# A change to a kernel

A Trainium2 kernel in Tile. Each change is traced through the code before it is run; then its result is given, and at the end why.

## The inputs

From the reference program:

~~~python
kernel_name = 'mk_cond_seq_d4_seqx_r4_e9a80c'
~~~

The reference program's inputs, by name, type and shape:

~~~text
x: float32 [4, 512, 288]
cond_1152: float32 [4, 288]
L0_cond_w_adaln: float32 [288, 1728]
L0_cond_b_adaln: float32 [1728]
L0_cond_w_qkv: float32 [288, 864]
L0_cond_b_qkv: float32 [864]
L0_cond_w_proj: float32 [288, 288]
L0_cond_b_proj: float32 [288]
L0_cond_w_gate: float32 [288, 4]
L0_cond_w1: float32 [4, 288, 1152]
L0_cond_b1: float32 [4, 1152]
L0_cond_w2: float32 [4, 1152, 288]
L0_cond_b2: float32 [4, 288]
L1_cond_W_qkv: float32 [288, 864]
L1_cond_b_qkv: float32 [864]
L1_cond_W_proj: float32 [288, 288]
L1_cond_b_proj: float32 [288]
L1_cond_W_fc1: float32 [288, 1152]
L1_cond_b_fc1: float32 [1152]
L1_cond_W_fc2: float32 [1152, 288]
L1_cond_b_fc2: float32 [288]
L1_cond_W_ada: float32 [288, 1728]
L1_cond_b_ada: float32 [1728]
L2_cond_P: float32 [288, 64]
L2_cond_W: float32 [2016, 288]
L2_cond_b: float32 [2016]
L3_cond_ln1_w: float32 [288]
L3_cond_ln1_b: float32 [288]
L3_cond_wq: float32 [288, 288]
L3_cond_wk: float32 [288, 288]
L3_cond_wv: float32 [288, 288]
L3_cond_wo: float32 [288, 288]
L3_cond_wo_b: float32 [288]
L3_cond_ln2_w: float32 [288]
L3_cond_ln2_b: float32 [288]
L3_cond_fc1_w: float32 [288, 1152]
L3_cond_fc1_b: float32 [1152]
L3_cond_fc2_w: float32 [1152, 288]
L3_cond_fc2_b: float32 [288]
L3_cond_ada_w: float32 [288, 1728]
L3_cond_ada_b: float32 [1728]
~~~

## The kernel

This version passes the check below. Parts that the changes do not touch are left out, as marked.

~~~python
from contextlib import ExitStack
import concourse.bass as bass
import concourse.tile as tile
from concourse import mybir
from concourse.masks import make_identity
from concourse._compat import with_exitstack
F32 = mybir.dt.float32
I32 = mybir.dt.int32
AF = mybir.ActivationFunctionType
ALU = mybir.AluOpType
AX = mybir.AxisListType
PSUM = bass.MemoryType.PSUM
B, T, C = 4, 512, 288
P = 128
NT = T // P
KC, CP = 3, 96
MC, RR = 2, 32
CR = (MC + 1) * P
H, D, DP = 16, 18, 32
NG, GH = 4, 4
# ... lines 21 to 23 left out
NF = FF // P
FW = 3
E = 4
HB = B // 2
HT = HB * NT
# ... lines 29 to 34 left out
RK = 64
# ... lines 36 to 40 left out
def kernel_body(ctx: ExitStack, tc: tile.TileContext, a: dict, out: bass.AP):
    nc = tc.nc
    cst = ctx.enter_context(tc.tile_pool(name="cst", bufs=1))
    wt = ctx.enter_context(tc.tile_pool(name="wt", bufs=1))
    stream = ctx.enter_context(tc.tile_pool(name="stream", bufs=3))
    bgp = ctx.enter_context(tc.tile_pool(name="bgp", bufs=2))
# ... lines 47 to 52 left out
    def misc(name):
        return bank("de", name)
    last = [None]
    def mm(*args, **kwargs):
        ins = nc.tensor.matmul(*args, **kwargs).ins
        if last[0] is not None:
            ordered(ins, last[0])
        last[0] = ins
# ... lines 61 to 71 left out
    def beside_of(engine, instruction):
        if engine in taken:
            ordered(instruction.ins, taken[engine])
# ... lines 75 to 77 left out
    ident = cst.tile([P, P], F32, tag="ident", name="ident")
# ... lines 79 to 83 left out
    earlier = cst.tile([P, E, E], F32, tag="earlier", name="earlier")
# ... lines 85 to 89 left out
    nc.gpsimd.affine_select(
        out=upper,
        in_=upper,
        compare_op=ALU.is_gt,
        fill=0.0,
        base=0,
        pattern=[[1, P]],
        channel_multiplier=-1,
# ... lines 98 to 100 left out
    def counted(name, n, step, base=0, along=0):
# ... lines 102 to 109 left out
    tiles = counted("tiles", 2 * NS1 + 1, P)
# ... lines 111 to 163 left out
            beside_of("DVE", nc.vector.tensor_copy(turned, got.rearrange("p n k -> p k n")))
# ... lines 165 to 181 left out
    def attention_weights(l):
        w = {}
        w["qk"] = wt.tile([P, MC, 2 * NG * P], F32, tag="wqk", name=f"wqk{l}")
# ... lines 185 to 194 left out
        def qk():
# ... lines 196 to 223 left out
    def second_weights(l):
        b1 = wt.tile([P, NF], F32, tag="b1", name=f"b1_{l}", bufs=2)
        w2 = []
        def part(n):
            f = slice(n * FW, (n + 1) * FW)
            w2.append(wt.tile([P, W2R], F32, tag="w2", name=f"w2_{l}_{n}", bufs=FW))
# ... lines 230 to 239 left out
    dram = ctx.enter_context(tc.tile_pool(name="dram", bufs=1, space=bass.MemoryType.DRAM))
    by_rows = [(0, 1)]
    gates, shifts, scales = {}, {}, {}
    def modulation(l):
        queue = nc.gpsimd
        bias = wt.tile([P, MC + 1, 6], F32, tag="adab", name=f"adab{l}", bufs=2)
        mod = wt.tile([P, 4, MC + 1, B], F32, tag="mod", name=f"mod{l}", bufs=2)
        gate = wt.tile([B, 2, C], F32, tag="gate", name=f"gate{l}", bufs=2)
        for i in range(2):
            gates[l, i] = dram.tile([B, C], F32, tag=f"gate{l}_{i}", name=f"gates{l}_{i}")
            if (l, i) in by_rows:
                for kept, n in ((shifts, "shift"), (scales, "scale")):
                    kept[l, i] = dram.tile([B, C], F32, tag=f"{n}{l}_{i}", name=f"{n}s{l}_{i}")
        def half(i):
# ... lines 254 to 289 left out
            def gated():
                own = gate[:, i, :]
                beside_of("DVE", nc.vector.tensor_add(own, own, ps[0:B, 0:C]))
# ... lines 293 to 346 left out
        for kc in range(KC):
# ... lines 348 to 359 left out
    def moments(name, b, eps):
# ... lines 361 to 364 left out
        def step(t):
            beside_of("DVE", nc.vector.bn_stats(st[:, t, :], x[:, b * NT + t, :]))
            nc.vector.bn_aggr(mv[:, t, :], st[:, t, :])
            if t == NT - 1:
                nc.vector.tensor_scalar_add(ve, mv[:, :, 1], eps)
                ins = nc.gpsimd.tensor_tensor(rstd, ve, mhalf, ALU.pow)
                if name == "ln0_0_0":
                    beside_of("POOL", ins)
        return mv, rstd, [lambda t=t: step(t) for t in range(NT)]
    def standardized(l, i, b, eps):
# ... lines 375 to 377 left out
        def scaled(t):
            def one(o, i):
                beside_of(
                    "DVE",
                    nc.vector.tensor_scalar(
                        o, i, mv[:, t, 0:1], rstd[:, t : t + 1], ALU.subtract, ALU.mult
# ... lines 384 to 388 left out
    def at_once(normed):
        xn, steps = normed
        for step in steps:
            step()
        return xn
    def laid(xn, hT, l, i, b, mod):
        def evacuate(o, ps, kc):
            take(
                "ACT",
                nc.scalar.activation(
# ... lines 399 to 401 left out
                    bias=mod[:, 2 * i, kc, b : b + 1],
                    scale=mod[:, 2 * i + 1, kc, b : b + 1],
                ),
            )
        yield from transposed(xn, hT, f"ln{l}_{i}_{b}t", evacuate)
    def turned(name, pool=act):
        return pool.tile([P, MC + 1, T], F32, tag="hT", name=name)
    def spread(row, n):
        return row.unsqueeze(1).to_broadcast([1, n, row.shape[1]])
    def gate_of(l, i, b, pool=act, tag="g", bufs=2):
        g = pool.tile([P, C], F32, tag=tag, name=f"g{l}_{i}_{b}", bufs=bufs)
        row = gates[l, i][b : b + 1, :]
        beside_of("SP", nc.sync.dma_start(g, row.partition_broadcast(P)))
        return g
    pT = cst.tile([RK, C + 2], F32, tag="pT", name="pT")
    nc.sync.dma_start(pT[:, 0:C], a["pT"])
    nc.gpsimd.memset(pT[:, C : C + 2], 0.0)
    uT = cst.tile([2 * RK, C], F32, tag="uT", name="uT")
    back = cst.tile([RK, RK], F32, tag="back", name="back")
    ue = cst.tile([CP, B, KC, RK], F32, tag="ue", name="ue")
    ef = cst.tile([2 * RK, 2 * HB, RK], F32, tag="ef", name="ef")
    halves = [slice(h * RK, (h + 1) * RK) for h in range(2)]
    def reflector(n, k):
        v = bgp.tile([RK, C + 2], F32, tag="v", name=f"{n}_{k}", bufs=4)
        r = RK - 1 - k
        nc.sync.dma_start(v[0:r, 0 : C + 2 - k], spread(pT[r : r + 1, k : C + 2], r))
        return v
    def headed(k, v, n):
        beside_of("DVE", nc.vector.tensor_copy(v[0:n, 0:1], v[0:n, C - k : C - k + 1]))
        return v[0:n, C - k + 1 : C - k + 2]
    def dots(k, m, v, n):
        junk = bgp.tile([RK, C], F32, tag="junk", name=f"junk_{k}", bufs=1)
        w = small.tile([RK, 1], F32, tag="w", name=f"w_{k}")
        ins = nc.vector.tensor_tensor_reduce(
            out=junk[0:n, 0 : m.shape[1]],
# ... lines 437 to 440 left out
            op0=ALU.mult,
            op1=ALU.add,
# ... lines 443 to 445 left out
    def reflect(k, m, v, n):
        c = headed(k, v, n)
        w, _ = dots(k, m[0:n, k:C], v[0:n, 0 : C - k], n)
        w2 = small.tile([RK, 1], F32, tag="w2", name=f"w2_{k}")
        nc.vector.scalar_tensor_tensor(w2[0:n], w, -1.0, c, ALU.mult, ALU.mult)
        nc.vector.scalar_tensor_tensor(
            m[0:n, k:C], v[0:n, 0 : C - k], w2[0:n], m[0:n, k:C], ALU.mult, ALU.add
        )
    def reflections():
        nc.gpsimd.memset(back, 0.0)
        nc.gpsimd.affine_select(
            out=back,
            in_=back,
            compare_op=ALU.not_equal,
            fill=1.0,
            base=1 - RK,
            pattern=[[1, RK]],
            channel_multiplier=1,
        )
        ps = bank("de", "psback")
        nc.tensor.matmul(ps[0:RK, 0:C], lhsT=back, rhs=pT[:, 0:C], start=True, stop=True)
        nc.vector.tensor_copy(pT[:, 0:C], ps[0:RK, 0:C])
        for k in range(RK):
# ... lines 469 to 471 left out
            alpha, tail = pT[0:n, k : k + 1], pT[0:n, k + 1 : C]
            hd, c = pT[0:n, C : C + 1], pT[0:n, C + 1 : C + 2]
            n2, nrm, sgn = one("n2"), one("nrm"), one("sgn")
            rest, ins = dots(k, tail, tail, n)
            beside_of("DVE", ins)
            nc.vector.scalar_tensor_tensor(n2, alpha, alpha, rest, ALU.mult, ALU.add)
            nc.vector.tensor_scalar(sgn, alpha, 0.0, 2.0, ALU.is_ge, ALU.mult)
            in_turn("POOL", nc.gpsimd.tensor_tensor(nrm, n2, phalf[0:n], ALU.pow))
            yield
            sn, den, rden = one("sn"), one("den"), one("rden")
            beside_of("DVE", nc.vector.scalar_tensor_tensor(sn, sgn, -1.0, nrm, ALU.add, ALU.mult))
            nc.vector.tensor_add(hd, alpha, sn)
            nc.vector.tensor_mul(den, sn, hd)
            nc.vector.tensor_scalar_max(den, den, TINY)
            nc.vector.reciprocal(rden, den)
            nc.vector.scalar_tensor_tensor(c, rest, 0.0, rden, ALU.is_gt, ALU.mult)
            if n > 1:
                v = reflector("v", k)
                yield
                yield
                reflect(k, pT, v, n - 1)
    def subspace():
        nc.gpsimd.memset(uT[0:RK], 0.0)
        nc.gpsimd.tensor_copy(uT[0:RK, 0:RK], ident[0:RK, 0:RK])
        kept = dram.tile([RK, C + 2], F32, tag="kept", name="kept")
        nc.sync.dma_start(kept, pT)
        def loaded(k):
            v = bgp.tile([RK, C + 2], F32, tag="v", name=f"u_{k}", bufs=4)
            r = RK - 1 - k
            nc.sync.dma_start(v[:, 0 : C + 2 - k], kept[r : r + 1, k:].partition_broadcast(RK))
            return v
        ahead = [loaded(RK - n) for n in (1, 2, 3)]
        yield
        yield
        for k in range(RK - 1, -1, -1):
            v = ahead.pop(0)
            if k > 2:
                ahead.append(loaded(k - 3))
            reflect(k, uT, v, RK)
            yield
        nc.sync.dma_start(uT[RK : 2 * RK], uT[0:RK])
        yield
        yield
    def exponential():
        flat = dram.tile([B, RK * RK], F32, tag="flat", name="flat")
        parts, side = RK * RK // WR, 3
        bias = bgp.tile([side * RR, WR], F32, tag="rbias", name="rbias", bufs=1)
        nc.gpsimd.memset(bias, 0.0)
        for first in range(0, parts, side):
            ns = range(first, min(first + side, parts))
            pieces = []
            for q, n in enumerate(ns):
                piece = stream.tile([CP, KC, C], F32, tag="st", name=f"wr_{n}")
                nc.sync.dma_start(piece[:, :, 0:WR], a["wrot"][n])
                pieces.append(piece)
                to = bias[q * RR : q * RR + B]
                cols = slice(n * WR, (n + 1) * WR)
                nc.sync.dma_start(to, a["brot"][:, cols].partition_broadcast(B))
# ... lines 530 to 532 left out
            for kc in range(KC):
                for q in range(len(ns)):
                    nc.tensor.matmul(
                        ps[q * RR : (q + 1) * RR, 0:WR],
                        lhsT=siluT[:, kc, :],
                        rhs=pieces[q][:, kc, 0:WR],
                        start=(kc == 0),
                        stop=(kc == KC - 1),
                    )
            vs = bgp.tile([side * RR, WR], F32, tag="rv", name=f"rv_{first}", bufs=2)
            rows = slice(0, len(ns) * RR)
            nc.vector.tensor_add(vs[rows], ps[rows, 0:WR], bias[rows])
            for q, n in enumerate(ns):
                nc.sync.dma_start(flat[:, n * WR : (n + 1) * WR], vs[q * RR : q * RR + B])
            yield
        up = bgp.tile([2 * RK, HB, RK], F32, tag="m", name="up")
        for h, r in enumerate(halves):
            own = flat[h * HB : (h + 1) * HB, :]
            nc.sync.dma_start(up[r], own.rearrange("b (i j) -> i b j", j=RK))
# ... lines 552 to 554 left out
        def both(n):
            ps = [bank("de", f"{n}_{h}") for h in range(2)]
            return [t[r, :].rearrange("p (m j) -> p m j", j=RK) for t, r in zip(ps, halves)]
        def products(ps, n, left, right):
            for m in range(n):
                for h, r in enumerate(halves):
                    nc.tensor.matmul(
                        ps[h][:, m, :], lhsT=left(r, m), rhs=right(r, m), start=True, stop=True
                    )
        def turned_round(n, t):
            ps = both(n)
            products(ps, HB, lambda r, m: t[r, m, :], lambda r, m: ident[r, r])
            return ps
        ps = turned_round("psup", up)
        s = bgp.tile([2 * RK, HB, RK], F32, tag="s", name="skew", bufs=1)
        ns = bgp.tile([2 * RK, HB, RK], F32, tag="ns", name="nskew", bufs=1)
        for h, r in enumerate(halves):
            nc.vector.tensor_sub(s[r], up[r], ps[h][:, 0:HB, :])
        nc.vector.tensor_scalar_mul(ns, s, -(2.0**-NSQ))
# ... lines 574 to 576 left out
        for k in range(NTAYLOR, 1, -1):
            ps = both(f"pst_{k}")
            products(ps, HB, lambda r, n: ns[r, n, :], lambda r, n: m[r, n, :])
            m2 = bgp.tile([2 * RK, HB, RK], F32, tag="m", name=f"m_{k}")
            for h, r in enumerate(halves):
                nc.vector.scalar_tensor_tensor(
                    m2[r], ps[h][:, 0:HB, :], 1.0 / k, s[r], ALU.mult, ALU.add
# ... lines 584 to 586 left out
        ps = turned_round("psm", m)
        nc.vector.tensor_copy(ef[:, 0:HB, :], m)
        for h, r in enumerate(halves):
            nc.vector.tensor_copy(ef[r, HB : 2 * HB, :], ps[h][:, 0:HB, :])
        yield
        for k in range(NSQ):
            ps = both(f"pss_{k}")
            n = 2 * HB
            products(ps, n, lambda r, m: ef[r, (m + HB) % n, :], lambda r, m: ef[r, m, :])
            for h, r in enumerate(halves):
                nc.vector.scalar_tensor_tensor(
                    ef[r], ef[r], 2.0, ps[h][:, 0:n, :], ALU.mult, ALU.add
                )
            yield
    def rotation():
        yield from reflections()
        yield from subspace()
        for b in range(B):
            ps = bank("de", f"psue_{b}")
            for kc in range(KC):
                nc.tensor.matmul(
                    ps[0:CP, kc * RK : (kc + 1) * RK],
                    lhsT=uT[halves[b // HB], kc * CP : (kc + 1) * CP],
                    rhs=ef[halves[b // HB], b % HB, :],
                    start=True,
                    stop=True,
                )
            nc.vector.tensor_copy(
                ue[:, b, :, :],
                ps[0:CP, 0 : KC * RK].rearrange("p (k j) -> p k j", j=RK),
            )
            yield
    beside, aside = [rotation()], [exponential()]
    inside = [False]
    def tick(both=False):
        for works in (beside, aside)[: 1 + both]:
            while works and next(works[0], works) is works:
                works.pop(0)
    def attention(l, w, mod, eps, feed, ticks, hT=None, then=None, also=()):
        name = f"a{l}"
        groups = [(b, g) for b in range(B) for g in range(NG)]
        inside[0] = True
        with ExitStack() as es:
            pool = es.enter_context(tc.tile_pool(name=name, bufs=2))
            hTs, xns, vs, qks, raws, outs, gbs = {}, {}, {}, {}, {}, {}, {}
            dens, ps = {}, {}
            def activations(b):
                hTs[b] = turned(f"{name}hT{b}")
                yield from laid(xns.pop(b), hTs[b], l, 0, b, mod)
            def values(b, t0):
# ... lines 637 to 641 left out
                def product(n, c):
                    q = slice((t0 + n) * P, (t0 + n + 1) * P)
                    mm(
                        ps[n][:, 0:C],
                        lhsT=rows_of(hTs[b], c, n, q),
                        rhs=rows_of(w["v"], c, n, slice(0, C)),
# ... lines 648 to 663 left out
            def queries_and_keys(r):
                yield
                b, g = groups[r]
                ps = [bank("de", f"{name}psqk{r}_{s}") for s in range(2)]
                for s in range(2):
                    rows = slice(s * RR, (s + 1) * RR)
                    mm(
                        ps[s],
                        lhsT=w["qkr"][rows, g * P : (g + 1) * P],
                        rhs=hTs[b][rows, MC, :],
                        start=True,
                        stop=False,
                    )
                for s in range(2):
                    j = s * NG + g
                    for q in (slice(0, T // 2), slice(T // 2, T)):
                        for c in range(MC):
                            yield
                            mm(
                                ps[s][:, q],
                                lhsT=w["qk"][:, c, j * P : (j + 1) * P],
                                rhs=hTs[b][:, c, q],
                                start=False,
                                stop=(c == MC - 1 and q.stop == T),
                            )
                    t = pool.tile([P, T], F32, tag=f"qk{s}", name=f"{name}qk{r}_{s}", bufs=tags["qk0"])
                    nc.scalar.activation(t, ps[s], AF.Identity, bias=w["bqk"][:, j : j + 1])
                    qks[r, s] = t
            def heads_rows(i):
                return slice(i * DP, (i + 1) * DP)
            def row_max(r, t, i):
                m = maxima[r % 2].rearrange("p t (h d) -> p t h d", d=DP)
                ps = bank("sc", f"{name}m{r}_{t}_{i}")
                mm(
                    ps,
                    lhsT=qks[r, 0][heads_rows(i), t * P : (t + 1) * P],
                    rhs=qks[r, 1][heads_rows(i), :],
                    start=True,
                    stop=True,
                )
                take("DVE", nc.vector.tensor_reduce(m[:, t, i, D : D + 1], ps, AX.X, ALU.max))
            def weight(r, t, i):
                ps = bank("sc", f"{name}s{r}_{t}_{i}")
                mm(
# ... lines 708 to 724 left out
            def sums(r, t):
                b, g = groups[r]
                for i in range(GH):
                    mm(
                        av[i * DP : i * DP + D + 1, :],
                        lhsT=vs[b][:, t, g * GH + i, :],
                        rhs=ps.pop((r, t, i)),
# ... lines 732 to 738 left out
            def shift(r):
                ps = misc(f"{name}sh{r}")
                m = maxima[r % 2]
                for t in range(NT):
                    mm(
                        ps[:, t * P : (t + 1) * P],
                        lhsT=m[:, t, :],
                        rhs=ident,
# ... lines 747 to 751 left out
                take("DVE", nc.vector.tensor_sub(q, q, ps))
            def places(t, c, row, n):
                if c < MC:
                    return [(t[row : row + n, c * T : (c + 1) * T], slice(0, T))]
                return [
                    (
                        t[i * OR + row : i * OR + row + n, MC * T :],
                        slice(i * T // 2, (i + 1) * T // 2),
# ... lines 760 to 762 left out
            def collect(r):
                b, g = groups[r]
                raw = raws.pop(r)
# ... lines 766 to 776 left out
                for i, k, c, row in runs(g):
                    for j in range(k):
                        f = slice((i + j) * DP, (i + j) * DP + D)
                        for o, q in places(outs[b, "o"], c, row + j * D, D):
                            nc.gpsimd.dma_start(o, raw[f, q])
            def invert(r):
                b, g = groups[r]
                den = dens.pop(r)
                beside_of("DVE", nc.vector.reciprocal(den, den))
                one = pool.tile([GH, T], F32, tag="one", name=f"{name}one{r}", bufs=1)
# ... lines 787 to 791 left out
            def divide(b, c):
                o, r = outs[b, "o"], outs[b, "r"]
                rows, q = [slice(0, HC * D)], slice(c * T, (c + 1) * T)
                if c == MC:
                    n = (H - MC * HC) * D
                    rows, q = [slice(0, n), slice(OR, OR + n)], slice(MC * T, MC * T + T // 2)
                for i in rows:
                    beside_of("DVE", nc.vector.tensor_mul(o[i, q], o[i, q], r[i, q]))
            def biased(b):
                bg = pool.tile([P, C], F32, tag="bg", name=f"{name}bg{b}", bufs=1)
                def product():
                    beside_of("POOL", nc.gpsimd.tensor_mul(bg, gbs[b], w["bp"]))
                def added(t):
                    xt = x[:, b * NT + t, :]
                    beside_of("POOL", nc.gpsimd.tensor_add(xt, xt, bg))
# ... lines 807 to 966 left out
            drain(feed.second())
# ... lines 968 to 982 left out
    class Feed:
        pace, both = 1200, False
# ... lines 985 to 988 left out
        ahead = 3 * NF
# ... lines 990 to 993 left out
        def loads(self, l):
            w1, second = [], []
            self.weights = w1, second
            def first(n):
                w1.append(matrix(first_weights(l, n)))
# ... lines 999 to 1008 left out
        def went(self, columns):
            self.streamed += 0 if self.alone else columns
            if self.streamed >= self.pace:
                self.streamed -= self.pace
                tick(self.both)
        def hidden(self, chunks):
            ps = [bank("sc", f"{self.name}h{i}_{f}") for i, f in chunks]
            for r, (i, f) in enumerate(chunks):
                hT, w1 = self.its[i][0:2]
                mm(
                    ps[r][:, 0 : self.width],
                    lhsT=rows_of(w1[f // FW], MC, r, slice(f % FW * P, (f % FW + 1) * P)),
                    rhs=rows_of(hT, MC, r, slice(0, self.width)),
# ... lines 1022 to 1025 left out
            for r, (i, f) in enumerate(chunks):
                hT, w1, b1, _, func = self.its[i]
                for c in range(MC):
                    mm(
                        ps[r][:, 0 : self.width],
                        lhsT=w1[f // FW][:, c, f % FW * P : (f % FW + 1) * P],
                        rhs=hT[:, c, 0 : self.width],
# ... lines 1033 to 1045 left out
        def contraction(self, i):
            hm, w2 = self.hms.pop(i), self.its.pop(i)[3]
            for t in range(self.width // P):
                ps = bank("de", f"{self.name}o{i}_{t}")
                for f in range(NF):
                    mm(
# ... lines 1052 to 1074 left out
        def others(self, pool):
# ... lines 1076 to 1079 left out
            def run(n):
                while jobs and n > 0:
# ... lines 1082 to 1085 left out
                    if jobs[0][2] == 0:
                        jobs.pop(0)
            for k in range(0, len(chunks), 4):
# ... lines 1089 to 1091 left out
                            run(1)
                        self.its[i] = self.ready(i)
                        hm = pool.tile([P, NF, self.width], F32, tag="hm", name=f"{self.name}hm{i}")
                        self.hms[i] = [hm[:, n, :] for n in range(NF)]
                for _ in self.hidden(chunks[k : k + 4]):
                    self.breathe()
                for i, f in chunks[k : k + 4]:
                    if f == NF - 1:
                        jobs.append([i, self.contraction(i), tiles * NF])
                if jobs:
                    left = max(1, NF * (jobs[0][0] + 1) // 4 - k // 4)
                    run(-(-jobs[0][2] // left))
            run(len(chunks) * tiles)
    class Dense(Feed):
        pace = 1000
        def __init__(self, l, mod, eps, func, store):
            super().__init__(f"f{l}", B)
            self.l, self.mod = l, mod
            self.eps, self.func, self.store = eps, func, store
            self.b2 = wt.tile([P, C], F32, tag="b2", name=f"{self.name}b2", bufs=2)
            nc.sync.dma_start(self.b2, a[f"b2_{l}"].partition_broadcast(P))
            self.hTs, self.gbs = {}, {}
        def begin(self, b=0):
            self.xn, steps = standardized(self.l, 1, b, self.eps)
            return steps
        def activations(self, b=0):
            self.hTs[b] = turned(f"{self.name}hT{b}")
            yield from laid(self.xn, self.hTs[b], self.l, 1, b, self.mod)
        def ready(self, b):
# ... lines 1121 to 1124 left out
            return self.hTs.pop(b), w1, bias, lambda f: row_of(w2, f), self.func
        def event(self, b, f):
            if b + 1 < B and f == 2:
                for step in self.begin(b + 1):
                    step()
            if b + 1 < B and f == 5:
                yield from self.activations(b + 1)
        def contract(self, b, t, ps):
            tt = b * NT + t
            y = act.tile([P, C], F32, tag="gated", name=f"{self.name}r{b}_{t}", bufs=3)
            take("DVE", nc.vector.tensor_add(y, ps, self.b2))
# ... lines 1136 to 1142 left out
    class Experts(Feed):
        pace, both = 1500, True
# ... lines 1145 to 1148 left out
        ahead = 14
        def __init__(self, l, eps):
            super().__init__(f"e{l}", NF0 + NS1)
            self.l, self.eps = l, eps
            self.w1s, self.w2s, self.b2s, self.xss, self.hTs = {}, {}, {}, {}, {}
# ... lines 1154 to 1156 left out
            def kept(tag, shape):
                return dram.tile(shape, F32, tag=tag, name=tag)
            self.w1c = kept("w1c", [E * P * FW, W1R])
            self.w2c = a[f"w2_{l}"].rearrange("e p (n f) c -> (e p n) (f c)", f=FW)
            self.xm = [kept(f"xm{h}", [(h + 1) * HB * T, C]) for h in range(2)]
            self.eo = [kept(f"eo{h}", [n * SW, C]) for h, n in enumerate((NS, NS1))]
# ... lines 1163 to 1166 left out
            self.place, self.two = pair("place", [2, HT], I32), pair("two", [2, HT])
            self.wrow, self.token = pair("wrow", [NS1, FW], I32), pair("token", [2 * NS1], I32)
            self.erow = pair("erow", [NS1], I32)
            self.left = wt.tile([P, 5, E], F32, tag="left", name="left")
# ... lines 1171 to 1173 left out
        def loads(self, l):
            w1c = self.w1c.rearrange("(e p n) c -> e p n c", e=E, n=FW)
            got = [lambda: features(self.wg[:, :, 0:E], a["wgate"])]
            def copied(dst, src):
                got.append(lambda: nc.sync.dma_start(dst, src))
            for e in range(E):
                w1 = a[f"w1_{l}"][e].rearrange("n q k c -> q n k c")
                f = 0
                while f < MC * P:
                    n = min(P - f % P, CP - f % CP)
                    c = slice(f // P * FW * P, (f // P + 1) * FW * P)
                    copied(w1c[e, f % P : f % P + n, :, c], w1[f % CP : f % CP + n, :, f // CP, :])
                    f += n
                for r in range(P // RR):
                    c = slice(MC * FW * P, (MC + 1) * FW * P)
                    copied(w1c[e, r * RR : (r + 1) * RR, :, c], w1[CP - RR : CP, :, KC - 1, :])
# ... lines 1190 to 1194 left out
        def modulated(self, b):
# ... lines 1196 to 1200 left out
            def loaded():
                for n, kept in (("sh", shifts), ("sc", scales)):
                    t = (self.pool or act).tile(
                        [P, C],
                        F32,
                        tag="mrow" if self.pool else "gated",
                        name=f"{name}{n}",
                        bufs=2 if self.pool else 3,
                    )
                    row = kept[self.l, 1][b : b + 1, :]
                    beside_of("SP", nc.sync.dma_start(t, row.partition_broadcast(P)))
                    rows[n] = t
            def scaled(t):
                o, i = xm[:, t, 0:C], x[:, b * NT + t, :]
                beside_of(
                    "DVE",
                    nc.vector.scalar_tensor_tensor(
                        o, i, mv[:, t, 0:1], rows["sc"], ALU.subtract, ALU.mult
                    ),
                )
                nc.vector.scalar_tensor_tensor(
                    o, o, rstd[:, t : t + 1], rows["sh"], ALU.mult, ALU.add
                )
                if t == NT - 1:
                    h, q = b // HB, slice(b % HB * T, (b % HB + 1) * T)
                    for k in range(h, 2):
                        r = slice(h * HB * T + q.start, h * HB * T + q.stop)
                        to = self.xm[k][r, :].rearrange("(t p) c -> p t c", p=P)
                        beside_of("SP", nc.sync.dma_start(to, xm[:, :, 0:C]))
            return loaded, steps + [lambda t=t: scaled(t) for t in range(NT)]
# ... lines 1231 to 1275 left out
            take("DVE", nc.vector.tensor_copy(lT, ps[:, 0:P]))
# ... lines 1277 to 1283 left out
        def placed(self, h):
# ... lines 1285 to 1300 left out
            ahead = t3("aheads", [HT + 1, E])
# ... lines 1302 to 1320 left out
            left, g, la, lb, lk = [self.left[:, k, :] for k in range(5)]
# ... lines 1322 to 1369 left out
            ns, nf = (NF0, E - 1) if h == 0 else (NS1, 2 * E - 1)
# ... lines 1371 to 1408 left out
            inside = wide[:, n * (m + 1) : n * (2 * m + 1)].rearrange("p (n m) -> p n m", n=n)
# ... lines 1410 to 1420 left out
            for j in range(2):
                o = inside[:, j * HT : (j + 1) * HT, :]
                own = tokens[:, h * HT : (h + 1) * HT]
# ... lines 1424 to 1457 left out
                take("DVE", nc.vector.tensor_copy(self.listed, ps[:, 0:m]))
# ... lines 1459 to 1461 left out
                take("DVE", nc.vector.tensor_add(self.token[1][:, 0:k], ps[:, 0:k], rest))
# ... lines 1463 to 1473 left out
        def beside(self, r, jobs, pieces, spaced):
            if r == 10:
                loaded, steps = self.modulated(0)
                loaded()
                spaced(steps)
            if r == 13:
                loaded, steps = self.modulated(1)
# ... lines 1481 to 1503 left out
        def first_part(self, i, n):
            inside = i == 0 or i % 2 == 1 or n == 0
# ... lines 1506 to 1530 left out
        def activations(self, i=0):
            xs = self.xss.pop(i)
            hT = self.hTs[i] = turned(f"{self.name}hT{i}")
# ... lines 1534 to 1562 left out
        def contract(self, i, t, ps):
            y = act.tile([P, C], F32, tag="gated", name=f"{self.name}r{i}_{t}", bufs=3)
            take("ACT", nc.scalar.copy(y, ps))
            take("DVE", nc.vector.tensor_add(y, y, self.b2s[i]))
# ... lines 1567 to 1570 left out
            if t == SW // P - 1:
                self.w2s.pop(i)
                self.b2s.pop(i)
        def fetched(self, h, t):
            if t == 0:
                self.ys = self.scratch(f"{self.name}y{h}").rearrange("p (n j c) -> p n j c", j=2, c=C)
            for j in range(2):
                self.gathered(
                    self.ys[:, t % 2, j, :], self.eo[h], self.place[h][:, j, t : t + 1]
                )
            if t % NT == 0:
                self.gb[t // NT] = gate_of(self.l, 1, h * HB + t // NT)
        def combined(self, h, t):
            tt = h * HT + t
            y, c, g = self.ys[:, t % 2], self.two[h][:, :, t : t + 1], self.gb[t // NT]
            def weighted(j):
                ins = nc.vector.scalar_tensor_tensor(
                    y[:, j, :], y[:, j, :], c[:, j], g, ALU.mult, ALU.mult
                )
                in_turn("DVE", ins)
# ... lines 1591 to 1596 left out
        def breathe(self):
            self.since += 1
            if self.gathers and self.since % 3 == 0:
                self.gathers.pop(0)()
            if self.fine and self.since % 4 == 0:
                self.fine.pop(0)()
        def event(self, i, f):
            for step in self.plan.pop((i, f), ()):
                step()
            return
            yield
        def finish(self, l, mod, eps, loads):
# ... lines 1609 to 1612 left out
            def second_half():
                for b in range(HB, B):
# ... lines 1615 to 1622 left out
            def next_block():
                self.next = turned(f"a{l}hT0")
                drain(laid(self.xn, self.next, l, 0, 0, mod))
            self.routing = second_half()
            last = self.items - 1
            for n, load in enumerate(loads):
                at(NS // 2 + n, 4, load)
            def gather(i):
# ... lines 1631 to 1633 left out
                for n in range(FW):
                    if i < last:
                        self.gathers.append(lambda n=n: self.first_part(i + 1, n))
                    self.gathers.append(lambda n=n: self.second_part(i, n))
# ... lines 1638 to 1645 left out
            def gathered(left):
                while len(self.gathers) > left():
                    self.gathers.pop(0)()
# ... lines 1649 to 1655 left out
            def rows_of_batch(b):
                loaded, rest[b] = self.modulated(b)
                loaded()
            def two_of(b):
                for step in rest[b][0:2]:
                    step()
                rest[b] = rest[b][2:]
            def placed():
                while self.fine:
                    self.fine.pop(0)()
            def both(*steps):
                for step in steps:
                    step()
            b0, b1 = (lambda: two_of(HB)), (lambda: two_of(HB + 1))
            self.fine = [
                b0, b0, b0, b0, lambda: None,
                piece, piece, lambda: both(piece, lambda: rows_of_batch(HB + 1)),
                piece, lambda: both(b1, piece), lambda: both(b1, piece),
# ... lines 1674 to 1678 left out
            def combine():
                steps = [[] for _ in range(5 * HT + 4)]
                for t in range(HT):
                    steps[5 * t].append(lambda t=t: self.fetched(0, t))
                    for k, step in zip((4, 5, 7), combining(0, t)):
                        steps[5 * t + k].append(step)
                self.fine = [lambda some=some: both(*some) for some in steps]
            at(NS + 1, 0, combine)
            at(last - 1, 4, placed)
            at(last - 1, 5, normed)
            at(last, 5, next_block)
            with ExitStack() as es:
                self.pool = es.enter_context(tc.tile_pool(name=self.name, bufs=2))
                for n in range(1, FW):
                    self.first_part(1, n)
                rows_of_batch(HB)
                drain(self.activations(1))
                self.others(self.pool)
            also = []
            for t in range(HT):
                first, second, third = combining(1, t)
                for k, step in (
                    (4 * t + 3, lambda t=t: self.fetched(1, t)),
                    (4 * t + 8, first),
                    (4 * t + 10, second),
                    (4 * t + 10, third),
                ):
                    also.append((k // 8, k % 8, step))
            also.sort(key=lambda one: one[:2])
            return self.next, also
    def choose(name, lg, rank, cw):
        shape = [P, NT, E, E]
        def four(n):
            return small.tile(shape, F32, tag=n, name=f"{name}{n}", bufs=1)
        ahead, tie = four("ahead"), four("tie")
        other = lg.unsqueeze(2).to_broadcast(shape)
        own = lg.unsqueeze(3).to_broadcast(shape)
        nc.vector.tensor_tensor(ahead, other, own, ALU.is_gt)
        nc.vector.tensor_tensor(tie, other, own, ALU.is_equal)
        nc.vector.tensor_mul(tie, tie, earlier.unsqueeze(1).to_broadcast(shape))
        nc.vector.tensor_add(ahead, ahead, tie)
        nc.vector.tensor_reduce(rank, ahead, AX.X, ALU.add)
# ... lines 1721 to 1726 left out
        nc.vector.scalar_tensor_tensor(p, rank, 2.0, p, ALU.is_lt, ALU.mult)
        s = small.tile([P, NT], F32, tag="se", name=f"{name}se", bufs=2)
        nc.vector.tensor_reduce(s, p, AX.X, ALU.add)
# ... lines 1730 to 1732 left out
    def rotate():
        with ExitStack() as es:
            pool = es.enter_context(tc.tile_pool(name="rot", bufs=2))
            for b in range(B):
                xT = pool.tile([CP, KC, T], F32, tag="xT", name=f"xT{b}")
                for _ in transposed(
# ... lines 1739 to 1741 left out
                    lambda o, ps, kc: nc.scalar.copy(o, ps),
                    CP,
                ):
                    pass
                ps = misc(f"rw{b}")
                for kc in range(KC):
                    nc.tensor.matmul(
                        ps[0:RK, :],
                        lhsT=ue[:, b, kc, :],
                        rhs=xT[:, kc, :],
                        start=(kc == 0),
                        stop=(kc == KC - 1),
# ... lines 1754 to 1756 left out
                for t in range(NT):
                    ps = misc(f"rd{b}_{t}")
                    nc.tensor.matmul(
                        ps[:, 0:C], lhsT=wT[:, t * P : (t + 1) * P], rhs=uT[0:RK], start=True, stop=True
# ... lines 1761 to 1764 left out
    mod, work = modulation(0)
# ... lines 1766 to 1769 left out
    for _ in range(2):
        next(work)
    load_x(1)
    load_x(2)
    load_x(3)
    feed = Experts(0, 1e-6)
    attention(0, w, mod, 1e-6, feed, 4, then=work)
    w, loads = attention_weights(1)
    mod, work = modulation(1)
    aside.append(work)
    hT, also = feed.finish(1, mod, 1e-6, loads)
    feed = Dense(1, mod, 1e-6, AF.Gelu_apprx_tanh, False)
    mod, work = modulation(3)
    beside.append(work)
    attention(1, w, feed.mod, 1e-6, feed, 4, hT=hT, also=also)
    w, loads = attention_weights(3)
    for load in loads:
        load()
    feed.finish()
    while beside:
        tick()
    feed = Dense(3, mod, 1e-5, AF.Gelu, True)
    turning = rotate()
    next(turning)
    xn = at_once(standardized(3, 0, 0, 1e-5))
    next(turning)
    hT = turned("a3hT0")
    drain(laid(xn, hT, 3, 0, 0, mod))
    drain(turning)
    attention(3, w, mod, 1e-5, feed, 4, hT=hT)
    feed.finish()
def _chunks(w):
    import numpy as np
    return np.ascontiguousarray(w.reshape(KC, CP, -1).transpose(1, 0, 2))
# ... lines 1804 to 1808 left out
def _layout(i):
    import numpy as np
    a = {"x": i["x"], "cT": _chunks(i["cond_1152"].T)}
    def attention(l, wq, wk, wv, bq, bk, wp, bp):
        a[f"wqk{l}"] = _chunks(np.concatenate([_heads(wq), _heads(wk)], 1))
        a[f"wv{l}"] = _chunks(wv)
        b = np.zeros((2, H, DP), np.float32)
        if bq is not None:
            b[0, :, :D] = bq.reshape(H, D)
            b[1, :, :D] = bk.reshape(H, D)
        b[1, :, D] = 1.0
        a[f"bqk{l}"] = np.ascontiguousarray(b.reshape(2 * NG, P).T)
        p = np.zeros((H, DP, C), wp.dtype)
        p[:, :D] = wp.reshape(H, D, C)
        p[0, D] = bp
        a[f"wp{l}"] = np.ascontiguousarray(p.reshape(NG, P, C).transpose(1, 0, 2))
    def ada(l, w, b):
        a[f"ada{l}"] = np.stack([_chunks(w[:, j * C : (j + 1) * C]) for j in range(6)])
        a[f"adab{l}"] = np.ascontiguousarray(b.reshape(6, KC, CP).transpose(2, 0, 1))
        a[f"adag{l}"] = np.ascontiguousarray(b.reshape(6, C)[2::3])
    def mlp(l, w1, b1, w2, b2):
        w1 = w1.reshape(-1, KC, CP, NF // FW, FW * P).transpose(0, 3, 2, 1, 4)
# ... lines 1831 to 1834 left out
    for l, q in ((0, "L0_cond_"), (1, "L1_cond_")):
# ... lines 1836 to 1838 left out
        cut = [slice(n * C, (n + 1) * C) for n in range(3)]
        attention(
# ... lines 1841 to 1850 left out
    a["pT"] = np.ascontiguousarray(i["L2_cond_P"].T)
# ... lines 1852 to 1855 left out
    a["wrot"] = np.ascontiguousarray(w.reshape(CP, KC, -1, WR).transpose(2, 0, 1, 3))
# ... lines 1857 to 1860 left out
    attention(3, i[q + "wq"], i[q + "wk"], i[q + "wv"], None, None, i[q + "wo"], i[q + "wo_b"])
    ada(3, i[q + "ada_w"], i[q + "ada_b"])
    for n in "wb":
        v = np.stack([i[q + f"ln1_{n}"], i[q + f"ln2_{n}"]])
        a[f"ln{n}3"] = np.ascontiguousarray(v.reshape(2, KC, CP).transpose(2, 0, 1))
# ... lines 1866 to 1882 left out
~~~

## The check

Each version is built for the chip and then run in the instruction-level simulator with its race detector on. The run must end, and the outputs must be finite and agree with the reference within bounds. A version can fail by a data race, a semaphore race, a deadlock, NaN or inf, wrong values, a read of memory that it has not written, or a refusal by the build. The simulator fills memory that was never written with NaN and refuses most reads of bytes that still belong to an earlier tile. Tile gives a tile its slot at its first write; tiles of one tag take their slots in the order in which the code first writes them, while other ready work may be reordered; a deadlock over slots is found when the kernel is built.

## Change 1, to the kernel above

~~~diff
--- before.py
+++ after.py
@@ -679,13 +679,15 @@
                     for q in (slice(0, T // 2), slice(T // 2, T)):
                         for c in range(MC):
                             yield
-                            mm(
-                                ps[s][:, q],
-                                lhsT=w["qk"][:, c, j * P : (j + 1) * P],
-                                rhs=hTs[b][:, c, q],
-                                start=False,
-                                stop=(c == MC - 1 and q.stop == T),
-                            )
+                            for z in range(4):
+                                zr = slice(z * 32, z * 32 + 32)
+                                mm(
+                                    ps[s][:, q],
+                                    lhsT=w["qk"][zr, c, j * P : (j + 1) * P],
+                                    rhs=hTs[b][zr, c, q],
+                                    start=False,
+                                    stop=(z == 3 and c == MC - 1 and q.stop == T),
+                                )
                     t = pool.tile([P, T], F32, tag=f"qk{s}", name=f"{name}qk{r}_{s}", bufs=tags["qk0"])
                     nc.scalar.activation(t, ps[s], AF.Identity, bias=w["bqk"][:, j : j + 1])
                     qks[r, s] = t
~~~

### Trace

1. The diff has one hunk, in `queries_and_keys`. The single `mm` per (s, q, c) becomes four, `for z in range(4)`, with `zr = slice(z * 32, z * 32 + 32)` cutting the partitions of `w["qk"]` and `hTs[b]`. The output `ps[s][:, q]` stays the same for all four. `start=False` is kept, and `stop` moves to z == 3 of the last trip. No pool tag, tile, semaphore or yield is added; `yield` stays outside the z loop. PSUM touched: the two banks of `ps = [bank("de", ...) for s in range(2)]`.

2. Operand shapes. `w["qk"]` is a `[P, MC, 2 * NG * P]` tile, that is [128, 2, 1024]. For s = 0, g = 0, j = 0, c = 0, z = 0 the lhsT is rows 0:32, columns 0:128, so K = 32 and M = 128. The rhs is `hTs[b][0:32, 0, 0:256]` from a `[P, MC + 1, T]` tile, N = 256. The last trip has j = s * NG + g = 7, c = 1, z = 3: rows 96:128, columns 896:1024, rhs columns 256:512. All slices are inside the tiles. lhsT and rhs start at the same partition, one of 0/32/64/96, which are the starts that a row tile may have. The shapes are legal.

3. Are the bytes read ones that somebody wrote? The union over z of `zr` is 0:128, exactly the rows that the old full-height matmul read in the same chunk c of the same two tiles. The writers are the weight load and `laid`, whose names and order the hunk leaves alone. No new byte is read, so the never-written question closes here.

4. Is the arithmetic kept? The old product over 128 rows becomes four sums over 32 rows each, all into the same 256 columns. Before them comes `mm(ps[s], lhsT=w["qkr"][rows, ...], start=True, stop=False)`, which writes all 512 columns and 128 partitions, clearing the bank's bits and then setting them. So z = 0 finds the bit set and accumulates, and z = 1, 2, 3 do too. `stop` is true only at z == 3, c == 1, q.stop == 512, the last instruction of the group. Issued strictly one after another, the sum would be right up to rounding.

5. Bank size: `ps[s]` holds 512 fp32 columns, 2 KiB, one whole bank. For one (s, q, c), the four outputs span the same 256 columns on partitions 0:128. That is four writes to one bank and all four quadrants of it, at the very same bytes.

6. What part of the array does each of the four use? The row tile comes from where lhsT and rhs start: z = 0 takes rows 0, z = 1 rows 32, z = 2 rows 64, z = 3 rows 96. With K = 32 each uses only its own row group. M = 128 makes each take all columns of the array. So they are four distinct row tiles of one tiling mode.

7. Do consecutive ones run at the same time? The Trainium skill's page on TensorE says that matmuls in distinct row groups run concurrently, with starts about 4 ns apart, while starts and ends stay in program order. At N = 256 the streaming alone lasts over 100 ns. So z = 1 starts while z = 0 is still writing, and z = 2 and z = 3 follow likewise. Program order on the queue fixes who starts and ends first; it does not keep the writes apart.

8. Is that harmful in one bank? The PSUM page of the Trainium skill states that different row tiles cannot access the same bank at the same time, that software must order them, and that two such TensorE writes into one bank and quadrant raise `PSUM_COLLISION` (with wrong sums without an error in the narrowest cases). Here the overlap is 256 columns wide, well over the four columns at which the error was measured.

9. Does anything printed order them? `mm` does `ins = nc.tensor.matmul(...).ins` and `ordered(ins, last[0])`. The body of `ordered` is in the lines left out, so whether it does more than fix the issue order cannot be read here. Both instructions are on TensorE, and for two TensorE instructions on the same tile Tile gives queue order only, relying on in-order PSUM writes; it does not separate different row tiles. The `z` loop contains no wait, no instruction on another engine, and no second bank. For z = 0 to z = 1 nothing lies between the two instructions at all: the `yield` comes only once per c.

10. How does the surrounding code treat row tiles? The pair of `w["qkr"]` matmuls uses rows s * 32 with one bank per s: row tile 0 to `ps[0]`, row tile 1 to `ps[1]`. `hidden` sends remainder r to `ps[r]` with `rows_of(..., MC, r, ...)`. `products` sends half h to `ps[h]`. In all three, each row tile has a bank of its own. In the hunk several row tiles share one.

11. Boundaries between old and new. The start matmul of s = 0 is row tile 0 into `ps[0]`; the first split one into `ps[0]` is z = 0, also row tile 0, so that pair shares a row group and queues. For s = 1 the start matmul was row tile 1 into `ps[1]`, and sixteen split matmuls of s = 0 precede the z = 0 of `ps[1]`, so that pair is far apart. Between c = 0, z = 3 and c = 1, z = 0 there is a yield, where other matmuls may be issued; if none is, row tile 96 and row tile 0 meet in the same bank again.

12. A middle trip: s = 1, q = 256:512, c = 0 writes `ps[1][:, 256:512]` from row tiles 0, 32, 64, 96 in turn. The same overlap occurs, as in each of the 8 (s, q, c) combinations of every r.

13. Reader side: `nc.scalar.activation(t, ps[s], ...)` follows the z == 3 matmul in the code and reads the whole bank. Ends are in program order, so waiting on the last one covers the group. No new trouble arises at this point, and no slot count changes, so no new cyclic wait appears.

14. Weighing: legality, coverage of rows, flags and reader ordering close. The row tiles do not: z = 0 and z = 1 of the first (s, q, c) already write `ps[0][:, 0:256]` from different row groups with no ordering beyond the queue. The conflict does not depend on a lucky schedule, since the four stand next to each other in one stream. Wrong sums could be its effect on the chip, but the race detector would meet the unordered writes first. The remaining doubt is the unseen body of `ordered`. The forecast is a PSUM bank conflict between row tiles, reported as a race.

Verdict before the run: it fails with a data race (chance of passing: 10 in 100).

### Result

The version failed with a data race.

~~~text
PsumBankConflict: PSUM bank conflict (core 0): PE WRITE(a0psqk0_0_305) and the earlier PE WRITE(a0psqk0_0_305) both use PSUM bank 1, partitions 0-31, and nothing orders them: the earlier instruction is PE instruction #27 and engine PE is only synchronized with PE instructions through #24. PSUM collision: two Tensor Engine matmuls from different row tiles (stationary operands at SBUF partitions 0 and 32, tiling mode 32x128) write the same PSUM bank quadrant (partitions 0-127 and 0-127) without ordering. The PE array runs different row tiles of one tiling mode concurrently; on trn2 this is NRT error 1004 (PSUM_COLLISION) at 4 or more fp32 columns per matmul and silently wrong sums at 1-2 columns.
Prior Instruction I-309 :  PE Matmult wait:S[DMAHW4_49]>=32 out=[dt.float32@a0psqk0_0_305_set:[[512, 128], [1, 256]]] in=[dt.float32@a0hT0_286_set:[[1536, 32], [1, 256]], dt.float32@wqk0_170_set:[[2048, 32], [1, 128]]] start_tensor_calc=False stop_tensor_calc=False tile_size=(32, 128) tile_position=(0, 0) 
Current Instruction I-310 :  PE Matmult out=[dt.float32@a0psqk0_0_305_set:[[512, 128], [1, 256]]] in=[dt.float32@a0hT0_286_set+49152:[[1536, 32], [1, 256]], dt.float32@wqk0_170_set+65536:[[2048, 32], [1, 128]]] start_tensor_calc=False stop_tensor_calc=False tile_size=(32, 128) tile_position=(32, 0) 
~~~

## Trying a fix

Steps 6 to 9 found it: `z = 0` and `z = 1` are PE instructions I-309 and I-310, `tile_position` (0, 0) and (32, 0), both of `tile_size` (32, 128), both into `a0psqk0_0_305`. A repair must keep row tiles of one mode from meeting unordered in a bank and quadrant. Uneven slices 0:96 and 96:128 alternate the mode, without needing more banks.

~~~diff
--- before.py
+++ after.py
@@ -680,6 +680,5 @@
                         for c in range(MC):
                             yield
-                            for z in range(4):
-                                zr = slice(z * 32, z * 32 + 32)
+                            for zr in (slice(0, CP), slice(CP, P)):
                                 mm(
                                     ps[s][:, q],
@@ -687,5 +686,5 @@
                                     rhs=hTs[b][zr, c, q],
                                     start=False,
-                                    stop=(z == 3 and c == MC - 1 and q.stop == T),
+                                    stop=(zr.stop == P and c == MC - 1 and q.stop == T),
                                 )
                     t = pool.tile([P, T], F32, tag=f"qk{s}", name=f"{name}qk{r}_{s}", bufs=tags["qk0"])
~~~

A 96-row slice should take the whole-height mode, as the old 128-row matmul did after the same 32-row start matmul, and the 32-row slice follows in the other mode. Each pair of different row tiles in `ps[s]` then has a mode change between. Both slices cover rows 0:128 once, and the last still closes the group. The risk is that the detector does not count the change from whole height to 32 rows as ordering. No bank or slot is added. Chance of passing: 82 in 100.

The patched version failed with a data race.

~~~text
PsumBankConflict: PSUM bank conflict (core 0): PE WRITE(a0psqk0_0_305) and the earlier PE WRITE(a0psqk0_0_305) both use PSUM bank 1, partitions 0-31, and nothing orders them: the earlier instruction is PE instruction #25 and engine PE is only synchronized with PE instructions through #24. PSUM collision: two Tensor Engine matmuls from different row tiles (stationary operands at SBUF partitions 0 and 96, tiling mode 32x128) write the same PSUM bank quadrant (partitions 0-127 and 0-127) without ordering. The PE array runs different row tiles of one tiling mode concurrently; on trn2 this is NRT error 1004 (PSUM_COLLISION) at 4 or more fp32 columns per matmul and silently wrong sums at 1-2 columns. Order the two with a semaphore wait, or put them on different banks. (neuron-cc's scheduler fences such pairs, in a pass concourse does not run; Tile serializes the accesses to each PSUM bank.)
[cut]
~~~

### A second try, on top of the first

The first try fell short. Its two slices are not the pair named. PE instruction #25 is the `w["qkr"]` matmul of s = 0 into `ps[0]`, at partition 0 in mode 32x128. The slice `CP:P` writes that bank from partition 96 in the same mode, and the whole-height slice between them gives no ordering that the message counts: PE is synchronized only through #24. For s = 1 the start is at partition 32, so the same pair arises there. The output after the message is cut. The message limits the hazard to row tiles of one tiling mode. A repair has to give the last 32 rows a mode that no other row tile uses in that bank. Two outputs of 64 partitions make it 32x64, both halves at row tile 96, and need no further bank, whose count is left out.

~~~diff
--- before.py
+++ after.py
@@ -681,11 +681,13 @@
                             yield
                             for zr in (slice(0, CP), slice(CP, P)):
-                                mm(
-                                    ps[s][:, q],
-                                    lhsT=w["qk"][zr, c, j * P : (j + 1) * P],
-                                    rhs=hTs[b][zr, c, q],
-                                    start=False,
-                                    stop=(zr.stop == P and c == MC - 1 and q.stop == T),
-                                )
+                                m = P if zr.stop == CP else P // 2
+                                for o in range(0, P, m):
+                                    mm(
+                                        ps[s][o : o + m, q],
+                                        lhsT=w["qk"][zr, c, j * P + o : j * P + o + m],
+                                        rhs=hTs[b][zr, c, q],
+                                        start=False,
+                                        stop=(zr.stop == P and c == MC - 1 and q.stop == T),
+                                    )
                     t = pool.tile([P, T], F32, tag=f"qk{s}", name=f"{name}qk{r}_{s}", bufs=tags["qk0"])
                     nc.scalar.activation(t, ps[s], AF.Identity, bias=w["bqk"][:, j : j + 1])
~~~

Each `ps[s]` now gets one row tile per mode: the start in 32x128, rows 0:96 at whole height, rows 96:128 in 32x64. The two halves share row tile 96 and write partitions 0:64 and 64:128, so every product is added once. The start matmul has set the bits in all quadrants. The risk is that the tile size is not derived from the 64 output partitions, or that the detector compares modes by their rows alone. No slot count changes. Chance of passing: 68 in 100.

The patched version passed the check.

The run confirms that three matmuls per (s, q, c) pass; the patched version was not run on a chip. By the message's rule of one tiling mode, the patch cures the fault, without a wait. It adds no order between the start matmul and the last 32 rows; it rests on their being in different modes, and no output printed gives the tile sizes of the patched matmuls. It gives up the four equal slices: the first covers 96 rows.

"A repair has to give the last 32 rows a mode" is too strong, since the second message also offers a semaphore wait or different banks. The first try's premise that a mode change between a pair is enough to repair it is false: the detector does not count it as an order.

## Why change 1 failed

The deciding rule comes from the messages and the Trainium skill's PSUM page: different row tiles of one tiling mode must not write one bank and quadrant at once, and software must order them. Queue order is not enough, nor does the detector count a whole-height matmul between the two as an order.

Before the change, each `ps[s]` had a single 32-row tile, that of `w["qkr"]`, and whole-height matmuls after it.

A chip is harmed too: the PSUM page measured error 1004 on trn2 at four or more fp32 columns. This kernel itself was not run on one.

The trace in hindsight. Steps 6 to 9 decided it and hold. The recount agrees: 2 × 2 × 2 = 8 groups, sixteen split matmuls per s, 256 columns per write.

Step 9 left open the unprinted body of `ordered`. The results settle that doubt: it gives no completion order that the detector counts.

Step 11 looked at the start matmul only against z = 0, and for s = 1 took distance in the queue as enough. The first try's run shows that the start matmul of s = 0 also collides with a later 32-row slice at partition 96, with a whole-height matmul between them. So every earlier write from another row tile of that mode in the same bank and quadrant that nothing orders before the write counts, not only the neighbour. In the patched version the 96-row slice and the two 64-column halves share no mode with the start matmul. Whether z = 3 also collides with the next c in the four-way split was not run.

To carry over. When a contraction is split along partitions into row tiles that write one PSUM bank, check the start partition and the tiling mode of each matmul, the group's start matmul included: different row tiles of one tiling mode must not write one bank and quadrant without an order stronger than the TensorE queue; a bank each, or different tiling modes as in the patched version, also cures it.
